# A change to a kernel

A Trainium2 kernel in raw Bass. Each change is traced through the code before it is run; then its result is given, and at the end why.

## The inputs

From the reference program:

~~~python
kernel_name = 'mk_gnn_resnorm_d1_gnn_r16_0762b3'
~~~

The reference program's inputs, by name, type and shape:

~~~text
x: float32 [512, 768]
src: int32 [16896]
dst: int32 [16896]
L0_gnn_W1: float32 [768, 6144]
L0_gnn_a_src1: float32 [8, 768]
L0_gnn_a_dst1: float32 [8, 768]
L0_gnn_b1: float32 [6144]
L0_gnn_W2: float32 [6144, 768]
L0_gnn_a_src2: float32 [1, 768]
L0_gnn_a_dst2: float32 [1, 768]
L0_gnn_b2: float32 [768]
~~~

## The kernel

This version passes the check below. Lines that stand in the diff are not repeated here, as marked.

~~~python
import concourse.bass as bass
from concourse import mybir
from contextlib import ExitStack
def gat_resnorm_kernel(nc, x, xT, src, dst, W1, as1, ad1, b1c, W2, as2, ad2, b2, out):
    f32, f32r, bf16 = mybir.dt.float32, mybir.dt.float32r, mybir.dt.bfloat16
    i32, f16 = mybir.dt.int32, mybir.dt.float16
    ALU, ACT = mybir.AluOpType, mybir.ActivationFunctionType
    N, D, H, E = 512, 768, 8, 16896
    NT, FT = N // 128, D // 128
    HALF = D // 2
    EJ = E // 128
    GROUPS = [27, 27, 26, 26, 26]
# ... lines 13 to 19 stand in the diff
    with ctx:
        def sem(name):
            s = ctx.enter_context(nc.semaphore(name))
            count[name] = 0
            return (name, s)
        def put(eng, waits, fn, done=None, by=1):
            for w in waits:
                if w is None:
                    continue
                (name, s), v = w
                if seen.get((eng, name), 0) < v:
                    seen[eng, name] = v
                    queue[eng].append(lambda e, s=s, v=v: e.wait_ge(s, v))
            if done is None:
                queue[eng].append(lambda e: fn())
                return None
            count[done[0]] += by
            queue[eng].append(lambda e: fn().then_inc(done[1], by))
            return (done, count[done[0]])
        def sb(name, shape, dt, where=ctx):
            return where.enter_context(nc.sbuf_tensor(name, shape, dt))
        V, A, G, T, S = nc.vector, nc.scalar, nc.gpsimd, nc.tensor, nc.sync
        xTh = sb("xTh", [128, FT, N], f32r)
        xTl = sb("xTl", [128, FT, N], f32r)
        CT = sb("CT", [128, NT, N], f32)
        Mk = sb("Mk", [128, NT, N], bf16)
        Wr = sb("Wr", [128, NR, D], f32)
        W2h = sb("W2h", [128, N2, D], f32r)
        W2l = sb("W2l", [128, N2, D], f32r)
        h32 = sb("h32", [128, 2, D], f32)
        hh = sb("hh", [128, NT, D], f32r)
        hl = sb("hl", [128, NT, D], f32r)
        abc = sb("abc", [128, 2, 2, D], f32)
        rb = sb("rb", [128, N], f32)
        idn = sb("idn", [128, 128], f32)
        oner = sb("oner", [128, 128], f32r)
        b1s = sb("b1s", [128, H * FT], f32)
        asd = sb("asd", [128, 2, 2, NT], f32)
        amx = sb("amx", [128, NT], f32)
        zm = sb("zm", [128, NT], f32)
        mc = sb("mc", [128, NT], f32)
        junk = sb("junk", [128, D], bf16)
        with ExitStack() as c1:
            W1h = sb("W1h", [128, FT, D], f32r, c1)
            W1l = sb("W1l", [128, FT, D], f32r, c1)
        c2 = ctx.enter_context(ExitStack())
        xr = sb("xr", [128, NT, D], f32, c2)
        res = sb("res", [128, NT, D], f32, c2)
        b2b = sb("b2b", [128, D], f32, c2)
        a2b = sb("a2b", [128, 2, D], f32, c2)
        st6 = sb("st6", [128, NT, 2, 6], f32, c2)
        mv = sb("mv", [128, NT, 2], f32, c2)
        rs = sb("rs", [128, NT, 2], f32, c2)
# ... lines 73 to 79 stand in the diff
            t2 = sb("t2", [128, EJ], i32, c3)
            t3 = sb("t3", [128, EJ], i32, c3)
# ... lines 82 to 87 stand in the diff
            ohs = sb("ohs", [128, OHR, 256], bf16, c3)
            ji = sb("ji", [128, 2, 2, N], i32, c3)
            jf = sb("jf", [128, 2, 2, N], i32, c3)
            cnt = sb("cnt", [128, 2, 2, N], i32, c3)
# ... lines 92 to 101 stand in the diff
            return [(O[t][:, 0:512], 0, 512), (O[4 + t // 2][:, 256 * (t % 2):256 * (t % 2) + 256], 512, 768)]
        ring = {"k": 0, "rel": [None, None]}
        def bank():
# ... lines 105 to 141 stand in the diff
        def split_w2(h, k):
            n, m = load_raw(W2[D * h + 128 * k:D * h + 128 * k + 128, :])
            q = w2["n"] % N2
            w2["n"] += 1
            mh = put("act", [m, w2["free"][q]], lambda: A.copy(W2h[:, q, :], Wr[:, n, :]), s_w2h)
            ml = put("pool", [m, mh, w2["free"][q]],
                     lambda: G.tensor_tensor(W2l[:, q, :], Wr[:, n, :], W2h[:, q, :].bitcast(f32), ALU.subtract), s_w2l)
            raw["free"][n] = ml
            w2_m[h, k] = (q, [mh, ml])
        abc_m, as_done = {}, {}
        def load_abc(h):
            abc_m[h] = [
                put("sp", [as_done.get(h - 2)],
                    lambda a=a, i=i: S.dma_start(abc[:, h % 2, i, :], a[h:h + 1, :].broadcast_to([128, D])),
                    s_abc[2 * (h % 2) + i], 16)
                for i, a in enumerate((as1, ad1))]
        m_io = put("pool", [], lambda: G.iota(ioi[:, :], pattern=[[1, N]], base=0, channel_multiplier=0), s_io)
        m_oner = put("pool", [], lambda: G.memset(oner[:, :].bitcast(f32), 1.0), s_cst)
        m_z = put("pool", [], lambda: G.memset(idn[:, :], 0.0), s_cst)
        m_idn = put("pool", [m_z], lambda: G.affine_select(
            out=idn[:, :], in_=idn[:, :], compare_op=ALU.not_equal, fill=1.0, base=0,
            pattern=[[-1, 128]], channel_multiplier=1), s_cst)
        m_iof = put("dve", [m_io], lambda: V.tensor_copy(iof[:, :], ioi[:, :]), s_iof)
        m_df = put("dve", [m_dst], lambda: V.tensor_copy(df[:, :], di[:, :]), s_key)
        put("dve", [m_src], lambda: V.tensor_scalar(t1[:, :], si[:, :], 127, None, ALU.bitwise_and), s_key)
        m_t2 = put("dve", [], lambda: V.tensor_scalar(t2[:, :], si[:, :], 1, 128, ALU.logical_shift_right, ALU.bitwise_and), s_key)
# ... lines 168 to 177 stand in the diff
        for k in range(FT):
# ... lines 179 to 185 stand in the diff
                m_ji[g] = put("act", [m_grp[g], m_jf.get(g - 2)],
                              lambda b=b: A.copy(ji[:, g % 2, b, :], O[2 * (g % 2) + b][:, :]), s_ji)
            to = cnt if g == 0 else jf
            m_jf[g] = None
            put("dve", [m_ji[g], m_cnt.get(g - 1)], lambda: V.tensor_scalar(
# ... lines 191 to 246 stand in the diff
                mk = put("pe", [rel, m, m_idn], lambda t=t: T.transpose(
                    bk[:, 128 * t:128 * t + 128], col[:, t:t + 1].broadcast_to([128, 128]), idn[:, :]),
                    s_bc if t == NT - 1 else None)
            return k, bk, mk
        def scores_1(h):
            par = h % 2
# ... lines 253 to 266 stand in the diff
                out=mc[:, :], in0=zm[:, :], scalar=SLOPE, in1=zm[:, :], op0=ALU.mult, op1=ALU.max), s_mc)
            for t in range(NT):
                mL[t] = put("dve", [mL[t]], lambda t=t: V.scalar_tensor_tensor(
                    out=L[:, t, :], in0=L[:, t, :], scalar=SLOPE, in1=L[:, t, :], op0=ALU.mult, op1=ALU.max), s_lk)
            P_m[h] = (mL, mm)
        def scores_2(h):
            mL, mm = P_m[h]
            km, bm, m_m = bcast(mc, mm)
            exps = []
            for t in range(NT):
                ms = put("dve", [mL[t], m_m], lambda t=t: V.tensor_tensor(L[:, t, :], L[:, t, :], bm[:, :], ALU.subtract), s_sub)
                exps.append(put("act", [ms], lambda t=t: A.activation(L[:, t, :], L[:, t, :], ACT.Exp), s_exp))
            ring["rel"][km] = ms
            P_m[h] = []
            for t in range(NT):
                mp = put("dve", [exps[t]], lambda t=t: V.scalar_tensor_tensor(
                    out=L[:, t, :], in0=L[:, t, :], scalar=1.0, in1=CT[:, t, :], op0=ALU.min, op1=ALU.mult), s_P)
                mh = put("act", [mp, A_done.get(h - 1)], lambda t=t: A.copy(Ph[:, t, :], L[:, t, :]), s_Ph)
# ... lines 285 to 297 stand in the diff
        y_m = {}
        def stage_A(h, c):
            k, bk, rel = bank()
            for t in range(NT):
                passes = ((hh, Ph, [hh_m[h, t], P_m[h][t][0]]), (hh, Pl, [P_m[h][t][1]]), (hl, Ph, [hl_m[h, t]]))
                for p, (ha, pa, ws) in enumerate(passes):
                    m = put("pe", [rel, *ws], lambda ha=ha, pa=pa, t=t, p=p: T.matmul(
                        bk[:, :], ha[:, t, 128 * c:128 * c + 128], pa[:, t, :],
# ... lines 306 to 418 stand in the diff
        outv = out.rearrange("(t p) f -> p t f", p=128)
        mr_m = {}
# ... lines 421 to 430 stand in the diff
            for i, (ob, lo, hi) in enumerate(pieces):
                mr = put("dve", [m, m_dn, m_xb, hl_m[H, d]], lambda d=d, ob=ob, lo=lo, hi=hi: V.scalar_tensor_tensor(
                    out=res[:, d, lo:hi], in0=ob, scalar=dn[:, d, 0:1], in1=xr[:, d, lo:hi], op0=ALU.mult, op1=ALU.add), s_res)
            mr_m[d] = mr
            for i in range(2):
                ms = put("dve", [mr], lambda d=d, i=i: V.bn_stats(st6[:, d, i, :], res[:, d, HALF * i:HALF * i + HALF]), s_st)
            mm = put("dve", [ms], lambda d=d: V.bn_aggr(mv[:, d, :], st6[:, d, :, :]), s_mv)
            mv1 = put("dve", [mm], lambda d=d: V.tensor_scalar(rs[:, d, 1:2], mv[:, d, 1:2], LN_EPS, None, ALU.add), s_mv)
            m1 = put("act", [mv1], lambda d=d: A.activation(rs[:, d, 0:1], rs[:, d, 1:2], ACT.Sqrt), s_rs)
            m2 = put("dve", [m1], lambda d=d: V.reciprocal(rs[:, d, 1:2], rs[:, d, 0:1]), s_mv)
            mf = put("dve", [m2], lambda d=d: V.tensor_scalar(
                res[:, d, :], res[:, d, :], mv[:, d, 0:1], rs[:, d, 1:2], ALU.subtract, ALU.mult), s_fin)
            last = put("sp", [mf], lambda d=d: S.dma_start(outv[:, d, :], res[:, d, :]), s_out, 16)
        queue["sp"].append(lambda e: e.wait_ge(last[0][1], last[1]))
        with nc.Block() as block:
            def run(name):
                def body(e):
                    for step in queue[name]:
                        step(e)
                return body
            block.sync(run("sp"))
            block.scalar(run("act"))
            block.vector(run("dve"))
            block.gpsimd(run("pool"))
            block.tensor(run("pe"))
def kernel(**inputs):
    import numpy as np
    import concourse.bacc as bacc
    from concourse import mybir as mb
    from concourse.bass_utils import run_bass_kernel_spmd
    nc = bacc.Bacc("TRN2", target_bir_lowering=False, num_devices=1)
    p = "L0_gnn_"
    x = np.asarray(inputs["x"])
    b1 = np.asarray(inputs[p + "b1"])
    given = [("x", x), ("xT", x.T), ("src", inputs["src"]), ("dst", inputs["dst"]), ("W1", inputs[p + "W1"]),
             ("as1", inputs[p + "a_src1"]), ("ad1", inputs[p + "a_dst1"]), ("b1c", b1.reshape(48, 128).T),
             ("W2", inputs[p + "W2"]), ("as2", inputs[p + "a_src2"]), ("ad2", inputs[p + "a_dst2"]),
             ("b2", inputs[p + "b2"])]
    arrays, args = {}, []
    for name, a in given:
        a = np.ascontiguousarray(np.asarray(a))
        arrays[f"in_{name}"] = a
        args.append(nc.dram_tensor(f"in_{name}", a.shape, mb.dt.from_np(a.dtype), kind="ExternalInput").ap())
    o = nc.dram_tensor("out_0", (512, 768), mb.dt.float32, kind="ExternalOutput").ap()
    gat_resnorm_kernel(nc, *args, o)
    r = run_bass_kernel_spmd(nc, [arrays], core_ids=[0])
    return r.results[0]["out_0"]
~~~

## The check

Each version is built for the chip and then run in the instruction-level simulator with its race detector on. The run must end, and the outputs must be finite and agree with the reference within bounds. A version can fail by a data race, a semaphore race, a deadlock, NaN or inf, wrong values, a read of memory that it has not written, or a refusal by the build. The simulator fills memory that was never written with NaN and refuses most reads of bytes that still belong to an earlier tile.

## Change 1, to the kernel above

~~~diff
--- before.py
+++ after.py
@@ -13,7 +13,7 @@
     OHR = 8
     FIELD = 4096
     SLOPE, EPS, LN_EPS, BIG = 0.2, 1e-16, 1e-5, 1e30
-    NR, N2 = 5, 3
+    NR, N2, NY, LASTC = 5, 4, 3, 3
     queue = {"sp": [], "act": [], "dve": [], "pool": [], "pe": []}
     count, seen = {}, {}
     ctx = ExitStack()
@@ -73,7 +73,6 @@
         dn = sb("dn", [128, NT, 2], f32, c2)
         sb("pad", [128, 9216 - (2 * NT * D + 3 * D + NT * 12 + 3 * NT * 2)], f32, c2)
         with ExitStack() as c3:
-            xTr = sb("xTr", [128, FT, N], f32, c3)
             si = sb("si", [128, EJ], i32, c3)
             di = sb("di", [128, EJ], i32, c3)
             t1 = sb("t1", [128, EJ], i32, c3)
@@ -82,6 +81,9 @@
             df = sb("df", [128, EJ], f32, c3)
             uf = sb("uf", [128, EJ], f32, c3)
             wf = sb("wf", [128, EJ], f32, c3)
+            nuf = sb("nuf", [128, EJ], f32, c3)
+            nwf = sb("nwf", [128, EJ], f32, c3)
+            dist = sb("dist", [128, 2, 256], f16, c3)
             ioi = sb("ioi", [128, N], i32, c3)
             iof = sb("iof", [128, N], f16, c3)
             ohd = sb("ohd", [128, OHR, N], bf16, c3)
@@ -92,10 +94,11 @@
         L = sb("L", [128, NT, N], f32)
         Ph = sb("Ph", [128, NT, N], f32r)
         Pl = sb("Pl", [128, NT, N], f32r)
-        y = sb("y", [128, 2, N], f32)
-        ex = sb("ex", [128, 2, N], f32)
+        y2 = sb("y2", [128, N], f32)
         gh = sb("gh", [128, FT, N], f32r)
         gl = sb("gl", [128, FT, N], f32r)
+        ys = [L[:, 0, :], L[:, 1, :], y2[:, :]]
+        exs = [L[:, 2, :], L[:, 3, :]]
         O = [ctx.enter_context(nc.psum_tensor(f"O{i}", [128, 512], f32)) for i in range(6)]
         R = [ctx.enter_context(nc.psum_tensor(f"R{i}", [128, 512], f32)) for i in range(2)]
         def Ocols(t):
@@ -105,37 +108,37 @@
             k = ring["k"] % 2
             ring["k"] += 1
             return k, R[k], ring["rel"][k]
-        s_edge, s_xT, s_b1, s_out = sem("s_edge"), sem("s_xT"), sem("s_b1"), sem("s_out")
+        s_edge, s_b1, s_out = sem("s_edge"), sem("s_b1"), sem("s_out")
         s_edg2 = sem("s_edg2")
         s_wr = [sem(f"s_wr{i}") for i in range(NR)]
         s_abc = [sem(f"s_abc{i}") for i in range(4)]
         s_xr, s_b2, s_a2 = sem("s_xr"), sem("s_b2"), [sem("s_a20"), sem("s_a21")]
         s_io, s_cst, s_iof, s_key = sem("s_io"), sem("s_cst"), sem("s_iof"), sem("s_key")
-        s_oh, s_hist, s_ji, s_jf, s_cnt, s_CT = (sem(n) for n in ("s_oh", "s_hist", "s_ji", "s_jf", "s_cnt", "s_CT"))
+        s_ds, s_os, s_oh, s_hist, s_ji, s_jf, s_cnt, s_CT = (sem(n) for n in ("s_ds", "s_os", "s_oh", "s_hist", "s_ji", "s_jf", "s_cnt", "s_CT"))
         s_CTt, s_mk = sem("s_CTt"), sem("s_mk")
-        s_xh, s_xl, s_w1h, s_w1l, s_w2h, s_w2l = (sem(n) for n in ("s_xh", "s_xl", "s_w1h", "s_w1l", "s_w2h", "s_w2l"))
+        s_w1d, s_xh, s_xl, s_w1h, s_w1l, s_w2h, s_w2l = (sem(n) for n in ("s_w1d", "s_xh", "s_xl", "s_w1h", "s_w1l", "s_w2h", "s_w2l"))
         s_B, s_h32, s_hh, s_hl, s_asd = (sem(n) for n in ("s_B", "s_h32", "s_hh", "s_hl", "s_asd"))
-        s_lk, s_bc, s_amx, s_zm, s_mc, s_L, s_sub, s_exp = (sem(n) for n in ("s_lk", "s_bc", "s_amx", "s_zm", "s_mc", "s_L", "s_sub", "s_exp"))
+        s_sm, s_lk, s_bc, s_amx, s_zm, s_mc, s_L, s_sub, s_exp = (sem(n) for n in ("s_sm", "s_lk", "s_bc", "s_amx", "s_zm", "s_mc", "s_L", "s_sub", "s_exp"))
         s_P, s_Ph, s_Pl, s_den, s_rb0, s_rb = (sem(n) for n in ("s_P", "s_Ph", "s_Pl", "s_den", "s_rb0", "s_rb"))
         s_A, s_y, s_ex, s_em, s_g, s_gh, s_gl, s_C = (sem(n) for n in ("s_A", "s_y", "s_ex", "s_em", "s_g", "s_gh", "s_gl", "s_C"))
         s_xb, s_D, s_dn, s_res, s_st, s_mv, s_rs, s_fin = (sem(n) for n in ("s_xb", "s_D", "s_dn", "s_res", "s_st", "s_mv", "s_rs", "s_fin"))
         m_src = put("sp", [], lambda: S.dma_start(si[:, :], src.rearrange("(p j) -> p j", p=128)), s_edge, 16)
         m_dst = put("sp", [], lambda: S.dma_start(di[:, :], dst.rearrange("(p j) -> p j", p=128)), s_edg2, 16)
-        m_xT = put("sp", [], lambda: S.dma_start(xTr[:, :, :], xT.rearrange("(t p) n -> p t n", p=128)), s_xT, 16)
         m_b1 = put("sp", [], lambda: S.dma_start(b1s[:, :], b1c), s_b1, 16)
         raw = {"n": 0, "free": [None] * NR}
-        def load_raw(rows):
+        def load_raw(rows, width=D):
             n = raw["n"] % NR
             raw["n"] += 1
-            m = put("sp", [raw["free"][n]], lambda: S.dma_start(Wr[:, n, :], rows), s_wr[n], 16)
+            m = put("sp", [raw["free"][n]], lambda: S.dma_start(Wr[:, n, 0:width], rows), s_wr[n], 16)
             return n, m
         w1_m, w2_m = {}, {}
         B_done, C_done, A_done = {}, {}, {}
-        def split_w1(h, k):
+        def split_w1(h, k, low="pool"):
             n, m = load_raw(W1[128 * k:128 * k + 128, D * h:D * h + D])
             mh = put("act", [m, B_done.get(h - 1)], lambda: A.copy(W1h[:, k, :], Wr[:, n, :]), s_w1h)
-            ml = put("pool", [m, mh, B_done.get(h - 1)],
-                     lambda: G.tensor_tensor(W1l[:, k, :], Wr[:, n, :], W1h[:, k, :].bitcast(f32), ALU.subtract), s_w1l)
+            eng = G if low == "pool" else V
+            ml = put(low, [m, mh, B_done.get(h - 1)],
+                     lambda: eng.tensor_tensor(W1l[:, k, :], Wr[:, n, :], W1h[:, k, :].bitcast(f32), ALU.subtract), s_w1l if low == "pool" else s_w1d)
             raw["free"][n] = ml
             w1_m[h, k] = [mh, ml]
         w2 = {"n": 0, "free": [None] * N2}
@@ -168,10 +171,13 @@
         m_t3 = put("dve", [], lambda: V.tensor_scalar(t3[:, :], si[:, :], 7, 1, ALU.logical_shift_right, ALU.bitwise_and), s_key)
         put("dve", [m_t2], lambda: V.tensor_tensor(uf[:, :], t1[:, :], t2[:, :], ALU.add), s_key)
         m_key = put("dve", [m_t3], lambda: V.tensor_scalar(wf[:, :], t3[:, :], float(FIELD - 1), 1.0, ALU.mult, ALU.add), s_key)
+        m_nu = put("dve", [m_key], lambda: V.tensor_scalar(nuf[:, :], uf[:, :], -1.0, None, ALU.mult), s_key)
+        m_nw = put("dve", [m_key], lambda: V.tensor_scalar(nwf[:, :], wf[:, :], -1.0, None, ALU.mult), s_key)
         def split_x(k):
-            mh = put("act", [m_xT], lambda: A.copy(xTh[:, k, :], xTr[:, k, :]), s_xh)
-            ml = put("pool", [mh, m_xT], lambda: G.tensor_tensor(
-                xTl[:, k, :], xTr[:, k, :], xTh[:, k, :].bitcast(f32), ALU.subtract), s_xl)
+            n, m = load_raw(xT[128 * k:128 * k + 128, :], N)
+            mh = put("act", [m], lambda: A.copy(xTh[:, k, :], Wr[:, n, 0:N]), s_xh)
+            ml = raw["free"][n] = put("pool", [mh, m], lambda: G.tensor_tensor(
+                xTl[:, k, :], Wr[:, n, 0:N], xTh[:, k, :].bitcast(f32), ALU.subtract), s_xl)
             return mh, ml
         load_abc(0)
         x_m = []
@@ -179,7 +185,7 @@
             x_m.append(split_x(k))
             split_w1(0, k)
         hist = {}
-        j = 0
+        j, m_act = 0, [None, None]
         m_ji, m_jf, m_cnt, m_grp = {}, {}, {}, {}
         def decode(g):
             for b in range(2):
@@ -191,56 +197,63 @@
                 to[:, 0, :, :], ji[:, g % 2, :, :], FIELD - 1, None, ALU.bitwise_and), s_jf)
             m_jf[g] = put("dve", [], lambda: V.tensor_scalar(
                 to[:, 1, :, :], ji[:, g % 2, :, :], 12, None, ALU.logical_shift_right), s_jf)
-            if g:
+            if 0 < g < len(GROUPS) - 1:
                 m_cnt[g] = put("pool", [m_jf[g], m_jf[0], m_cnt.get(g - 1)], lambda: G.tensor_tensor(
                     cnt[:, :, :, :], cnt[:, :, :, :], jf[:, :, :, :], ALU.add), s_cnt)
         for g, size in enumerate(GROUPS):
             for b in range(size):
                 r = j % OHR
-                put("dve", [m_iof, m_df, hist.get(j - OHR)], lambda r=r, j=j: V.tensor_scalar(
+                m_oh = put("dve", [m_iof, m_df, hist.get(j - OHR)], lambda r=r, j=j: V.tensor_scalar(
                     ohd[:, r, :], iof[:, :], df[:, j:j + 1], None, ALU.is_equal), s_oh)
-                m_oh = put("dve", [m_key], lambda r=r, j=j: V.tensor_scalar(
-                    ohs[:, r, :], iof[:, 0:256], uf[:, j:j + 1], wf[:, j:j + 1], ALU.is_equal, ALU.mult), s_oh)
+                if j % 3 == 2:
+                    z = (j // 3) % 2
+                    m_ds = put("act", [m_iof, m_nw, m_act[z]], lambda z=z, j=j: A.activation(
+                        dist[:, z, :], iof[:, 0:256], ACT.Abs, bias=nuf[:, j:j + 1], scale=1.0), s_ds)
+                    m_os = m_act[z] = put("act", [m_ds, hist.get(j - OHR)], lambda z=z, r=r, j=j: A.activation(
+                        ohs[:, r, :], dist[:, z, :], ACT.Relu, bias=wf[:, j:j + 1], scale=nwf[:, j:j + 1]), s_os)
+                else:
+                    m_os = put("dve", [m_key], lambda r=r, j=j: V.tensor_scalar(
+                        ohs[:, r, :], iof[:, 0:256], uf[:, j:j + 1], wf[:, j:j + 1], ALU.is_equal, ALU.mult), s_oh)
                 for q in range(2):
-                    hist[j] = put("pe", [m_oh, m_ji.get(g - 2)], lambda r=r, q=q, g=g, b=b, size=size: T.matmul(
+                    hist[j] = put("pe", [m_oh, m_os, m_ji.get(g - 2)], lambda r=r, q=q, g=g, b=b, size=size: T.matmul(
                         O[2 * (g % 2) + q][:, :], ohs[:, r, 128 * q:128 * q + 128], ohd[:, r, :],
                         start=(b == 0), stop=(b == size - 1)), s_hist)
                 j += 1
                 if b == 8 and g:
                     decode(g - 1)
             m_grp[g] = hist[j - 1]
+        sm_m, L_free = {}, [None, None]
         hl_m, hh_m, h32_free, asd_m, P_m, rb_m = {}, {}, [None, None], {}, {}, {}
-        pl_m, gh_m, gl_m, y_free, ex_free = {}, {}, {}, [None, None], [None, None]
-        def split_h(h, t, slot, get, a_ap, m_a):
-            mhh = put("act", slot + [A_done.get(h - 1)], lambda: A.copy(hh[:, t, :], get), s_hh)
-            par = h % 2
+        pl_m, gh_m, gl_m, y_free, ex_free = {}, {}, {}, [None] * NY, [None, None]
+        def sums_h(h, t, ready, get, a_ap, m_a):
             for i in range(2):
-                m = put("dve", slot + [m_a[i], A_done.get(h - 1) if i == 0 else as_done.get("junk")], lambda i=i: V.tensor_tensor_reduce(
-                    out=(hl[:, t, :], junk[:, :])[i], in0=get, in1=a_ap[:, i, :], op0=ALU.mult, op1=ALU.add, scale=1.0, scalar=0.0,
-                    accum_out=asd[:, par, i, t:t + 1]), s_asd)
-            asd_m[h] = m
-            as_done[h] = as_done["junk"] = m
-            mhl = put("dve", [mhh, m, A_done.get(h - 1)], lambda: V.tensor_tensor(
+                m = put("dve", [ready, m_a[i], as_done.get("junk")], lambda i=i: V.tensor_tensor_reduce(
+                    out=junk[:, :], in0=get, in1=a_ap[:, i, :], op0=ALU.mult, op1=ALU.add, scale=1.0, scalar=0.0,
+                    accum_out=asd[:, h % 2, i, t:t + 1]), s_asd)
+                as_done["junk"] = m
+            asd_m[h] = as_done[h] = m
+        def split_h(h, t, ready, get):
+            hh_m[h, t] = put("act", [ready, A_done.get(h - 1)], lambda: A.copy(hh[:, t, :], get), s_hh)
+            hl_m[h, t] = put("dve", [hh_m[h, t], A_done.get(h - 1)], lambda: V.tensor_tensor(
                 hl[:, t, :], get, hh[:, t, :].bitcast(f32), ALU.subtract), s_hl)
-            hh_m[h, t], hl_m[h, t] = mhh, mhl
-            return mhl
-        def stage_B(h, t):
-            ev = []
-            for c in range(2):
-                k, bk, rel = bank()
-                for f in range(FT):
-                    passes = ((xTh, W1h), (xTh, W1l), (xTl, W1h))
-                    for p, (xa, wa) in enumerate(passes):
-                        m = put("pe", [rel, *x_m[f], *w1_m[h, f]], lambda bk=bk, c=c, xa=xa, wa=wa, f=f, p=p: T.matmul(
-                            bk[:, 0:HALF], xa[:, f, 128 * t:128 * t + 128], wa[:, f, HALF * c:HALF * c + HALF],
-                            start=(f == 0 and p == 0), stop=(f == FT - 1 and p == 2)),
-                            s_B if (f == FT - 1 and p == 2) else None)
-                B_done[h] = m
-                e = put("act", [m, h32_free[t % 2]], lambda bk=bk, c=c: A.copy(
-                    h32[:, t % 2, HALF * c:HALF * c + HALF], bk[:, 0:HALF]), s_h32)
-                ring["rel"][k] = e
-                ev.append(e)
-            h32_free[t % 2] = split_h(h, t, [e], h32[:, t % 2, :], abc[:, h % 2, :, :], abc_m[h])
+        h32_m = {}
+        def half_B(h, t, c):
+            k, bk, rel = bank()
+            for f in range(FT):
+                for p, (xa, wa) in enumerate(((xTh, W1h), (xTh, W1l), (xTl, W1h))):
+                    end = f == FT - 1 and p == 2
+                    m = put("pe", [rel, *x_m[f], w1_m[h, f][0], w1_m[h, f][1] if p else None],
+                            lambda xa=xa, wa=wa, f=f, p=p, end=end: T.matmul(
+                                bk[:, 0:HALF], xa[:, f, 128 * t:128 * t + 128], wa[:, f, HALF * c:HALF * c + HALF],
+                                start=(f == 0 and p == 0), stop=end), s_B if end else None)
+            B_done[h] = m
+            h32_m[h, t] = ring["rel"][k] = put("act", [m, h32_free[t % 2]], lambda: A.copy(
+                h32[:, t % 2, HALF * c:HALF * c + HALF], bk[:, 0:HALF]), s_h32)
+        def sums_B(h, t):
+            sums_h(h, t, h32_m[h, t], h32[:, t % 2, :], abc[:, h % 2, :, :], abc_m[h])
+        def split_B(h, t):
+            split_h(h, t, h32_m[h, t], h32[:, t % 2, :])
+            h32_free[t % 2] = hl_m[h, t]
         def bcast(col, m):
             k, bk, rel = bank()
             for t in range(NT):
@@ -253,14 +266,14 @@
             ks, bs, ms = bcast(asd[:, par, 0, :], asd_m[h])
             kd, bd, md = bcast(asd[:, par, 1, :], asd_m[h])
             for t in range(NT):
-                m = put("dve", [ms, m_mk, A_done.get(h - 1)], lambda t=t: V.tensor_tensor_reduce(
+                m = put("dve", [ms, m_mk[t], A_done.get(h - 1)], lambda t=t: V.tensor_tensor_reduce(
                     out=Pl[:, t, :], in0=bs[:, :], in1=Mk[:, t, :], op0=ALU.add, op1=ALU.max, scale=1.0, scalar=-3e38,
                     accum_out=amx[:, t:t + 1]), s_amx)
             ring["rel"][ks] = m
             mz = put("dve", [m], lambda: V.tensor_tensor(zm[:, :], amx[:, :], asd[:, par, 1, :], ALU.add), s_zm)
             mL = []
             for t in range(NT):
-                mL.append(put("act", [md, m_CT, pl_m.get(h - 1)], lambda t=t: A.activation(
+                mL.append(put("act", [md, m_CT, *L_free], lambda t=t: A.activation(
                     L[:, t, :], bd[:, :], ACT.Identity, bias=asd[:, par, 0, t:t + 1], scale=1.0), s_L))
             ring["rel"][kd] = mL[-1]
             mm = put("dve", [mz], lambda: V.scalar_tensor_tensor(
@@ -285,13 +298,15 @@
                 pl_m[h] = put("pool", [mp, mh, A_done.get(h - 1)], lambda t=t: G.tensor_tensor(
                     Pl[:, t, :], L[:, t, :], Ph[:, t, :].bitcast(f32), ALU.subtract), s_Pl)
                 P_m[h].append((mh, pl_m[h]))
+            sm = None
+            for a, b in ((0, 1), (2, 3), (0, 2)):
+                sm = put("pool", [P_m[h][a][0], P_m[h][b][0], sm], lambda a=a, b=b: G.tensor_tensor(
+                    L[:, a, :], L[:, a, :], L[:, b, :], ALU.add), s_sm)
+            sm_m[h] = sm
         def denom(h):
             k, bk, rel = bank()
-            for t in range(NT):
-                for i, p in enumerate((Ph, Pl)):
-                    m = put("pe", [rel, P_m[h][t][i], m_oner], lambda t=t, i=i, p=p: T.matmul(
-                        bk[:, :], oner[:, :], p[:, t, :], start=(t == 0 and i == 0), stop=(t == NT - 1 and i == 1)),
-                        s_den if (t == NT - 1 and i == 1) else None)
+            m = put("pe", [rel, sm_m[h], m_oner], lambda: T.matmul(
+                bk[:, :], oner[:, :].bitcast(f32), L[:, 0, :], start=True, stop=True), s_den)
             m0 = put("dve", [m], lambda: V.tensor_scalar(rb[:, :], bk[:, :], EPS, None, ALU.add), s_rb0)
             ring["rel"][k] = m0
             rb_m[h] = put("dve", [m0], lambda: V.reciprocal(rb[:, :], rb[:, :]), s_rb)
@@ -306,113 +321,150 @@
                         start=(t == 0 and p == 0), stop=(t == NT - 1 and p == 2)),
                         s_A if (t == NT - 1 and p == 2) else None)
             A_done[h] = m
-            i = c % 2
-            my = put("dve", [m, rb_m[h], y_free[i]], lambda: V.tensor_tensor(y[:, i, :], bk[:, :], rb[:, :], ALU.mult), s_y)
+            my = put("dve", [m, rb_m[h], y_free[c % NY]], lambda: V.tensor_tensor(ys[c % NY], bk[:, :], rb[:, :], ALU.mult), s_y)
             ring["rel"][k] = my
             col = h * FT + c
-            y_m[h, c] = put("act", [my, m_b1, ex_free[i]], lambda: A.activation(
-                ex[:, i, :], y[:, i, :], ACT.Exp, bias=b1s[:, col:col + 1], scale=1.0), s_ex)
+            y_m[h, c] = put("act", [my, m_b1, ex_free[c % 2]], lambda: A.activation(
+                exs[c % 2], ys[c % NY], ACT.Exp, bias=b1s[:, col:col + 1], scale=1.0), s_ex)
         def elu(h, c):
-            i = c % 2
+            yt, et = ys[c % NY], exs[c % 2]
             col = h * FT + c
-            me = put("dve", [y_m[h, c]], lambda: V.tensor_scalar(ex[:, i, :], ex[:, i, :], 1.0, 1.0, ALU.min, ALU.subtract), s_em)
+            me = put("dve", [y_m[h, c]], lambda: V.tensor_scalar(et, et, 1.0, 1.0, ALU.min, ALU.subtract), s_em)
             mg = put("dve", [me, m_b1], lambda: V.scalar_tensor_tensor(
-                out=y[:, i, :], in0=y[:, i, :], scalar=b1s[:, col:col + 1], in1=ex[:, i, :], op0=ALU.add, op1=ALU.max), s_g)
-            ex_free[i] = mg
-            gh_m[h, c] = put("act", [mg, C_done.get((h - 1, c))], lambda: A.copy(gh[:, c, :], y[:, i, :]), s_gh)
-            gl_m[h, c] = put("pool", [mg, gh_m[h, c], C_done.get((h - 1, c))], lambda: G.tensor_tensor(
-                gl[:, c, :], y[:, i, :], gh[:, c, :].bitcast(f32), ALU.subtract), s_gl)
-            y_free[i] = gl_m[h, c]
-        def stage_C(h, c):
+                out=yt, in0=yt, scalar=b1s[:, col:col + 1], in1=et, op0=ALU.add, op1=ALU.max), s_g)
+            ex_free[c % 2] = L_free[1] = mg
+            gh_m[h, c] = put("act", [mg, C_done.get((h - 1, c))], lambda: A.copy(gh[:, c, :], yt), s_gh)
+        def elu_low(h, c):
+            gl_m[h, c] = put("dve", [gh_m[h, c], C_done.get((h - 1, c))], lambda: V.tensor_tensor(
+                gl[:, c, :], ys[c % NY], gh[:, c, :].bitcast(f32), ALU.subtract), s_gl)
+            y_free[c % NY] = L_free[0] = gl_m[h, c]
+        PIECES = [[p for t in (0, 1) for p in [(t, *Ocols(t)[1])]], [(0, *Ocols(0)[0])], [(1, *Ocols(1)[0])],
+                  [p for t in (2, 3) for p in [(t, *Ocols(t)[1])]], [(2, *Ocols(2)[0])], [(3, *Ocols(3)[0])]]
+        bank_m = {}
+        def stage_C(h, c, only=None):
             q, ws = w2_m[h, c]
             for p, (ga, wa) in enumerate(((gh, W2h), (gh, W2l), (gl, W2h))):
-                for t in range(NT):
-                    for i, (ob, lo, hi) in enumerate(Ocols(t)):
+                for n, group in enumerate(PIECES):
+                    for t, ob, lo, hi in group:
+                        if only not in (None, n):
+                            continue
                         first, last = (h == 0 and c == 0 and p == 0), (h == H - 1 and c == FT - 1 and p == 2)
-                        end = p == 2 and t == NT - 1 and i == 1
-                        m = put("pe", [*ws, gh_m[h, c], gl_m[h, c] if p == 2 else None, m_mk],
-                                lambda ga=ga, wa=wa, t=t, ob=ob, lo=lo, hi=hi, i=i, first=first, last=last: T.matmul(
+                        m = put("pe", [ws[0], ws[1] if p else None, gh_m[h, c], gl_m[h, c] if p == 2 else None, m_mk[NT - 1]],
+                                lambda ga=ga, wa=wa, t=t, ob=ob, lo=lo, hi=hi, first=first, last=last: T.matmul(
                                     ob, ga[:, c, 128 * t:128 * t + 128], wa[:, q, lo:hi],
-                                    start=first and (i == 0 or t % 2 == 0), stop=last, skip_group_check=True),
-                                s_C if end else None)
-            C_done[h, c] = m
-            w2["free"][q] = m
-        for h in range(H + 1):
-            if h < H:
+                                    start=first and (hi - lo == 512 or t % 2 == 0), stop=last, skip_group_check=True),
+                                s_C if p == 2 and (t, ob, lo, hi) is group[-1] and only in (n, None) and (only == n or n == 5) else None)
+            C_done[h, c] = w2["free"][q] = m
+            if only is not None:
+                bank_m[only] = m
+        def counts_end():
+            g = len(GROUPS) - 1
+            decode(g)
+            cv = CT[:, :, :].rearrange("p (b f) n -> p f b n", f=2)
+            for i in range(2):
+                m = put("dve", [m_cnt[g - 1], m_jf[g]], lambda i=i: V.tensor_tensor(
+                    cv[:, i, :, :], cnt[:, i, :, :], jf[:, i, :, :], ALU.add), s_CT)
+            return m
+        def masks():
+            out_m = []
+            for d in range(NT):
+                for s in range(NT):
+                    m = put("pe", [m_CT, m_idn, m_ji[len(GROUPS) - 1]], lambda d=d, s=s: T.transpose(
+                        O[d][:, 128 * s:128 * s + 128], CT[:, s, 128 * d:128 * d + 128], idn[:, :]),
+                        s_CTt if s == NT - 1 else None)
+                out_m.append(put("dve", [m], lambda d=d: V.tensor_scalar(
+                    Mk[:, d, :], O[d][:, :], 0.0, -BIG, ALU.is_equal, ALU.mult), s_mk))
+            return out_m
+        def mix(h, splits):
+            for c in range(FT):
+                stage_A(h, c)
+                if c > 1:
+                    elu_low(h, c - 2)
+                if c:
+                    elu(h, c - 1)
+                if c < len(splits):
+                    splits[c][0](*splits[c][1:])
+            elu(h, FT - 1)
+            elu_low(h, FT - 2)
+            elu_low(h, FT - 1)
+        load_abc(1)
+        for t in range(NT):
+            for c in range(2):
+                half_B(0, t, c)
+            sums_B(0, t)
+            split_B(0, t)
+            if t == 0:
+                m_CT = counts_end()
+            if t == 2:
+                m_mk = masks()
+        for k in range(FT):
+            split_w1(1, k, "dve" if k % 2 else "pool")
+        scores_1(0)
+        half_B(1, 0, 0)
+        scores_2(0)
+        half_B(1, 0, 1)
+        sums_B(1, 0)
+        half_B(1, 1, 0)
+        half_B(1, 1, 1)
+        denom(0)
+        sums_B(1, 1)
+        mix(0, [(split_w2, 0, t) for t in range(N2)])
+        for h in range(1, H):
+            if h + 1 < H:
+                load_abc(h + 1)
+            for t in range(NT):
+                if h > 1 or t > 1:
+                    for c in range(2):
+                        half_B(h, t, c)
+                    sums_B(h, t)
+                split_B(h, t)
+                if h > 1:
+                    split_w2(h - 1, t)
+            stage_C(h - 1, 0)
+            scores_1(h)
+            split_w2(h - 1, 4)
+            stage_C(h - 1, 1)
+            split_w2(h - 1, 5)
+            scores_2(h)
+            for c in range(2, FT):
+                stage_C(h - 1, c)
                 if h + 1 < H:
-                    load_abc(h + 1)
-                for t in range(NT):
-                    stage_B(h, t)
-                    if h and t < N2:
-                        split_w2(h - 1, t)
-                    if h == 0 and t == 0:
-                        decode(len(GROUPS) - 1)
-                        cv = CT[:, :, :].rearrange("p (b f) n -> p f b n", f=2)
-                        put("dve", [m_cnt[len(GROUPS) - 1]], lambda: V.tensor_copy(cv[:, 0, :, :], cnt[:, 0, :, :]), s_CT)
-                        m_CT = put("dve", [], lambda: V.tensor_copy(cv[:, 1, :, :], cnt[:, 1, :, :]), s_CT)
-                    if h == 0 and t == 2:
-                        for d in range(NT):
-                            for s in range(NT):
-                                m = put("pe", [m_CT, m_idn, m_ji[len(GROUPS) - 1]], lambda d=d, s=s: T.transpose(
-                                    O[d][:, 128 * s:128 * s + 128], CT[:, s, 128 * d:128 * d + 128], idn[:, :]),
-                                    s_CTt if s == NT - 1 else None)
-                            m_mk = put("dve", [m], lambda d=d: V.tensor_scalar(
-                                Mk[:, d, :], O[d][:, :], 0.0, -BIG, ALU.is_equal, ALU.mult), s_mk)
-            if h < H and h == 0:
-                scores_1(0)
-                scores_2(0)
-                for k in range(FT):
-                    split_w1(1, k)
-                denom(0)
-            if h:
-                for c in range(FT):
-                    stage_C(h - 1, c)
-                    if h < H:
-                        if c == 0:
-                            scores_1(h)
-                        if c == 1:
-                            scores_2(h)
-                        if h + 1 < H and c >= 3:
-                            split_w1(h + 1, c - 3)
-                    if c + N2 < FT:
-                        split_w2(h - 1, c + N2)
-                if h < H:
-                    denom(h)
-            if h < H:
-                for c in range(FT):
-                    stage_A(h, c)
-                    if c:
-                        elu(h, c - 1)
-                    if h and h + 1 < H and c >= 2 and c - 2 < 3:
-                        split_w1(h + 1, c + 1)
-                elu(h, FT - 1)
-                if h == H - 1:
-                    for t in range(N2):
-                        split_w2(h, t)
+                    split_w1(h + 1, c - 2)
+            denom(h)
+            if h + 1 < H:
+                mix(h, [(split_w1, h + 1, 4), (split_w1, h + 1, 5)])
+            else:
+                mix(h, [(split_w2, h, t) for t in range(N2)])
         b7 = B_done[H - 1]
         m_xr = put("sp", [b7], lambda: S.dma_start(xr[:, :, :], x.rearrange("(t p) f -> p t f", p=128)), s_xr, 16)
         m_b2 = put("sp", [b7], lambda: S.dma_start(b2b[:, :], b2.unsqueeze(0).broadcast_to([128, D])), s_b2, 16)
         m_a2 = [put("sp", [b7], lambda i=i, a=a: S.dma_start(a2b[:, i, :], a[0:1, :].broadcast_to([128, D])), s_a2[i], 16)
                 for i, a in enumerate((as2, ad2))]
+        for c in range(LASTC):
+            stage_C(H - 1, c)
+            if c + 4 < FT:
+                split_w2(H - 1, c + 4)
         for t in range(NT):
             m_xb = put("dve", [m_xr, m_b2], lambda t=t: V.tensor_tensor(xr[:, t, :], xr[:, t, :], b2b[:, :], ALU.add), s_xb)
-        hdone = C_done[H - 1, FT - 1]
-        evs = []
-        for t in range(NT):
-            for ob, lo, hi in Ocols(t):
-                e = put("act", [hdone, b7], lambda t=t, ob=ob, lo=lo, hi=hi: A.copy(res[:, t, lo:hi], ob), s_h32)
-            evs.append(e)
-            split_h(H, t, [e], res[:, t, :], a2b, m_a2)
+        evs = {}
+        for n in range(6):
+            for c in range(LASTC, FT):
+                stage_C(H - 1, c, only=n)
+            if n in (0, 3):
+                continue
+            t = {1: 0, 2: 1, 4: 2, 5: 3}[n]
+            for (ob, lo, hi), nn in zip(Ocols(t), (n, 3 * (t // 2))):
+                evs[t] = put("act", [bank_m[nn], b7], lambda t=t, ob=ob, lo=lo, hi=hi: A.copy(res[:, t, lo:hi], ob), s_h32)
+            sums_h(H, t, evs[t], res[:, t, :], a2b, m_a2)
+            split_h(H, t, evs[t], res[:, t, :])
         scores_1(H)
         scores_2(H)
+        m_sq = put("act", [m_idn], lambda: A.activation(rs[:, 0, 0:1], idn[:, 0:1], ACT.Sqrt), s_rs)
         kd, bd, rel = bank()
-        for t in range(NT):
-            for i, p in enumerate((Ph, Pl)):
-                for d in range(NT):
-                    m = put("pe", [rel, P_m[H][t][i]], lambda t=t, i=i, p=p, d=d: T.matmul(
-                        bd[:, 2 * d:2 * d + 2], p[:, t, 128 * d:128 * d + 128], oner[:, 0:2],
-                        start=(t == 0 and i == 0 and d == 0), stop=(t == NT - 1 and i == 1), skip_group_check=True),
-                        s_den if (t == NT - 1 and i == 1 and d == NT - 1) else None)
+        for d in range(NT):
+            m = put("pe", [rel, sm_m[H], m_oner], lambda d=d: T.matmul(
+                bd[:, 2 * d:2 * d + 2], L[:, 0, 128 * d:128 * d + 128], oner[:, 0:2].bitcast(f32),
+                start=(d == 0), stop=True, skip_group_check=True), s_den if d == NT - 1 else None)
         dnf = dn[:, :, :].rearrange("p t c -> p (t c)")
         m0 = put("dve", [m], lambda: V.tensor_scalar(dnf, bd[:, 0:2 * NT], EPS, None, ALU.add), s_dn)
         m_dn = put("dve", [m0], lambda: V.reciprocal(dnf, dnf), s_dn)
@@ -421,10 +473,10 @@
         for d in range(NT):
             pieces = [(O[d][:, 0:512], 0, 512), (O[4 + d % 2][:, 0:256], 512, 768)]
             for t in range(NT):
-                for p, (pa, ha, ws) in enumerate(((Ph, hh, [hh_m[H, t]]), (Pl, hh, []), (Ph, hl, [hl_m[H, t]]))):
+                for p, (pa, ha, ws) in enumerate(((Ph, hh, [hh_m[H, t], P_m[H][t][0]]), (Pl, hh, [P_m[H][t][1]]), (Ph, hl, [hl_m[H, t]]))):
                     for i, (ob, lo, hi) in enumerate(pieces):
                         end = t == NT - 1 and p == 2
-                        m = put("pe", [evs[-1], mr_m.get(d - 2), *ws], lambda d=d, t=t, p=p, pa=pa, ha=ha, ob=ob, lo=lo, hi=hi, i=i, end=end: T.matmul(
+                        m = put("pe", [evs[NT - 1], mr_m.get(d - 2), *ws], lambda d=d, t=t, p=p, pa=pa, ha=ha, ob=ob, lo=lo, hi=hi, i=i, end=end: T.matmul(
                             ob, pa[:, t, 128 * d:128 * d + 128], ha[:, t, lo:hi],
                             start=(t == 0 and p == 0), stop=end),
                             s_D if end and i == 1 else None)
~~~

### Trace

1. The hunks, in order.
 - Constants: N2 3 to 4, new NY=3 and LASTC=3. `xTr` goes; `nuf`, `nwf`, `dist` come. `y`/`ex` become `y2` plus views of L.
 - Semaphores: `s_xT` goes; `s_ds`, `s_os`, `s_w1d`, `s_sm` come. `load_raw` takes a width; `split_w1` may use DVE; `split_x` uses the Wr ring.
 - Counts: every third `ohs` is built by ACT; the last group's counts are added into CT by DVE.
 - `split_h`/`stage_B` are split into `sums_h`, `split_h`, `half_B`, `sums_B`, `split_B`. The denominator is one fp32 matmul on a Pool sum held in L[:,0].
 - `elu_low` moves to DVE; `stage_C` walks `PIECES` with an optional `only`; `counts_end`, `masks`, `mix` and a new main order follow.
 - Tail: banks are finished one by one with `bank_m`, an early Sqrt is issued, and the denominator uses L[:,0].

2. Space. Permanent buffers up to `junk`: 24576 (xTh, xTl) + 8192 + 4096 + 15360 + 24576 (W2h, W2l with four slots) + 6144 + 24576 (hh, hl) + 12288 + 2048 + 1024 + 192 + 64 + 48 + 1536 = 124720 bytes. The c1/c2 region adds 36864, giving 161584. L, Ph, Pl are 24576, y2 is 2048, gh and gl are 24576, for 212784. The limit by the Trainium skill's SBUF page is about 208 KiB = 212992. The four-slot W2 adds 6144 and y2 in place of the removed y/ex gives 6144 back. It fits. c3 is 46240 bytes, below the 51200 beside it.

3. Does a later tenant of the c3 bytes arrive too soon? L's first writer on ACT waits `m_CT`, which follows `m_cnt[g-1]` and `m_jf[g]`, the latter behind the last `hist`. PE waits `m_os` before each `hist`, so dist, nuf, nwf and ohs are finished too. The first Pl write is on DVE after `m_mk[t]`. gh and gl come later still. Closed.

4. Key logic on ACT: Abs(i - u), then Relu(-w*dist + w). Distance 0 gives w, distance 1 gives 0, larger gives a negative value cut to 0. w is 1 or 4096, exact in bf16. `m_nw` follows `m_nu` on DVE under the same `s_key`, so the wait covers both. Closed.

5. L as y/ex. `my` for c=0 writes L[:,0] after `rb_m`, which follows the PE read of L[:,0]; that read follows `sm`. The first `exs[0]` write follows `my`. The next head's L write waits `*L_free`, the last `elu_low` and last `mg`. In `mix`, stage_A(3) needs `y_free[0]` from elu_low(0), issued at c=2. Stage_A(2) needs `ex_free[0]` from elu(0), issued at c=1. No cycle.

6. W1 and h32. `split_w1(1,k)` waits `B_done[0]`; PE waits low halves for p>0 only, and p=0 uses xTh and W1h. `half_B(1,0,*)` and `half_B(1,1,*)` fill slots 0 and 1; `split_B(1,0)` and `split_B(1,1)` come before t=2 reuses slot 0. Closed.

7. PSUM start flags in `stage_C`: groups 0 and 3 hold the 256-column pieces. For bank 4, t=0 has start set and t=1 does not, so t=1 overwrites its cleared columns. This matches the PSUM page of the Trainium skill on `first_mm`.

8. Who increments `s_C`? The line is `s_C if p == 2 and (t, ob, lo, hi) is group[-1] and only in (n, None) and (only == n or n == 5) else None`. `group[-1]` is a tuple stored in `PIECES`. The loop `for t, ob, lo, hi in group` unpacks it, and `(t, ob, lo, hi)` builds a fresh tuple from variables. `is` compares identity, and the stored tuple is alive, so the new one is another object. The condition is False for n=0, for n=5 with `only=None`, and for every `only=n` call.

9. Consequence: `done` is None, so `put` appends `lambda e: fn()` and returns None. `C_done[h, c] = w2["free"][q] = m` stores None, and `bank_m[only] = m` stores None. `put` skips None waits, so there is no deadlock; the protection is simply absent.

10. Does another wait supply the order? Trip one: stage_C(0,0) reads slot q=0, then `scores_1(1)` issues PE transposes, and ACT waits `md` before the L writes. MATMULs complete in program order, as the tensor engine page states, so ACT's copy of split_w2(0,4) into slot 0 is ordered by accident. Trip two: stage_C(0,1) reads W2h and W2l slot 1 after those transposes. split_w2(0,5) has index 5, q=1. Its ACT copy waits only the load `m` and `w2["free"][1]`, which is None. Its place on ACT is before scores_2(1), and the latest PE result ACT waited for is `md`, earlier than stage_C(0,1). The Wr load waits only on the raw ring. Nothing orders the W2h[:, 1, :] write with the PE reads; the Pool W2l write adds only `mh`. This is a data race.

11. Tail: `evs[t] = put("act", [bank_m[nn], b7], ...)` waits None and b7 only. For n=1, ACT reads O[0] and O[4] while PE may still be issuing the c=3..5 matmuls into them. b7 precedes all of stage_C(7,*). That is a second unordered pair, on PSUM banks, and the PSUM page calls such overlap a collision.

12. Other spots: `m_sq` writes rs[:,0,0:1] on ACT and m1 rewrites it later on the same engine; a strict FIFO keeps the order, and m2 waits for the higher count. The gh copies for the next head are ordered through PE's later stage_A. The `oner` bitcast and fp32 L are plain fp32 matmul operands.

13. Weighing: the missing `s_C` increment is certain from the text and leaves W2 slot 1 unprotected already during head 1, then the O banks at the end. Values may come out wrong too, but the detector would meet the unordered accesses first. The forecast is a data race.

Verdict before the run: it fails with a data race (chance of passing: 4 in 100).

### Result

The version failed with a data race.

~~~text
RaceCondition: Single-core race (core 0)
WRITE(W2h) without proper synchronization with prior op READ(W2h) which is Pool instruction #36, but this WRITE is only synchronized with Pool instructions through #35.
Prior Instruction I-2983 :  PL TensorTensor wait:S[s_w2h]>=2 out=[dt.float32r@W2l_set+768:[[3072, 128], [1, 768]]] in=[dt.float32@Wr_set+3072:[[3840, 128], [1, 768]], dt.float32@W2h_set+768:[[3072, 128], [1, 768]]] op=AluOpType.subtract  update:S[s_w2l]++1
Current Instruction I-680 : ACT TensorCopy wait:S[s_wr3]>=80 out=[dt.float32r@W2h_set+768:[[3072, 128], [1, 768]]] in=[dt.float32@Wr_set+2304:[[3840, 128], [1, 768]]]  update:S[s_w2h]++1
~~~

## Trying a fix

Steps 8 to 10 found it: `is group[-1]` never holds, so `w2["free"][1]` is None when I-680, split_w2(0,5) on ACT, overwrites W2h slot 1. The missing `s_C` wait would also cover Pool #36, I-2983, through PE's wait for W2l. Restoring the increment also mends step 11's `bank_m`.

~~~diff
--- before.py
+++ after.py
@@ -354,5 +354,5 @@
                                     ob, ga[:, c, 128 * t:128 * t + 128], wa[:, q, lo:hi],
                                     start=first and (hi - lo == 512 or t % 2 == 0), stop=last, skip_group_check=True),
-                                s_C if p == 2 and (t, ob, lo, hi) is group[-1] and only in (n, None) and (only == n or n == 5) else None)
+                                s_C if p == 2 and t == group[-1][0] and only in (n, None) and (only == n or n == 5) else None)
             C_done[h, c] = w2["free"][q] = m
             if only is not None:
~~~

No group repeats a `t`, so comparing it marks exactly the last matmul of group 5 in a full call and of group n in an `only` call. C_done, the W2 slots and bank_m then carry real counts, all emitted before their waits, so no cycle arises, and no space is added. The remaining risk is a fault hidden later, chiefly the same-engine rewrite of rs after `m_sq` or the in-place Pool sums in L; a pass is more likely. Chance of passing: 77 in 100.

The patched version failed with a data race.

~~~text
RaceCondition: Single-core race (core 0)
WRITE(rs) without proper synchronization with prior op WRITE(rs) which is Activation instruction #513, but this WRITE is only synchronized with Activation instructions through #512.
Prior Instruction I-1415 : ACT Activation wait:S[s_cst]>=3 out=[dt.float32@rs_set:[[8, 128], [1, 1]]] in=[dt.float32@idn_set:[[128, 128], [1, 1]], 0, 1, 0] func=ActivationFunctionType.Sqrt  update:S[s_rs]++1
Current Instruction I-1417 : ACT Activation wait:S[s_mv]>=2 out=[dt.float32@rs_set:[[8, 128], [1, 1]]] in=[dt.float32@rs_set+1:[[8, 128], [1, 1]], 0, 1, 0] func=ActivationFunctionType.Sqrt  update:S[s_rs]++1
~~~

### A second try, on top of the first

The first cause held: the run no longer reports W2h and reaches the tail, where a fault hidden before now shows. I-1415 is `m_sq`, ACT instruction #513. It writes rs[:, 0, 0:1] and raises `s_rs` to 1. I-1417 is `m1` for d=0: it writes the same element and waits only for `mv1`, `s_mv` at 2. No DVE instruction behind `mv1` waits on `s_rs`, so ACT is synchronized with itself only through #512. Step 12 trusted queue order, which the detector does not accept between these two ACT writes. The line that added `m_sq` set it off. The repair has to make `m1` wait for `m_sq`; this keeps the early Sqrt and its target. For d above 0 the elements differ, and `seen` drops the repeated wait.

~~~diff
--- before.py
+++ after.py
@@ -489,5 +489,5 @@
             mm = put("dve", [ms], lambda d=d: V.bn_aggr(mv[:, d, :], st6[:, d, :, :]), s_mv)
             mv1 = put("dve", [mm], lambda d=d: V.tensor_scalar(rs[:, d, 1:2], mv[:, d, 1:2], LN_EPS, None, ALU.add), s_mv)
-            m1 = put("act", [mv1], lambda d=d: A.activation(rs[:, d, 0:1], rs[:, d, 1:2], ACT.Sqrt), s_rs)
+            m1 = put("act", [mv1, m_sq], lambda d=d: A.activation(rs[:, d, 0:1], rs[:, d, 1:2], ACT.Sqrt), s_rs)
             m2 = put("dve", [m1], lambda d=d: V.reciprocal(rs[:, d, 1:2], rs[:, d, 0:1]), s_mv)
             mf = put("dve", [m2], lambda d=d: V.tensor_scalar(
~~~

ACT waits until `s_rs` reaches 1 before the first `m1`, so the Sqrt of `m_sq` has completed. That Sqrt stands earlier in the same queue and depends on nothing after it, so the wait cannot deadlock. Later `m1` writes touch other elements, and `m2` still waits for a higher count. Only the short tail after this point is unchecked for races; wrong values remain possible but unlikely. Chance of passing: 93 in 100.

The patched version passed the check.

The patched version passed, which confirms both repairs together; it was not run on a chip. The first try's run shows that the W2h report is gone, and it passed the O copies, which wait through `bank_m`, without a report. Both lines cure and keep the change. A wait for `m_sq` on `mv1` would order the writes too, through DVE.

## Why change 1 failed

The rule for the first fault comes from the code: `is` compares identity, and `put` skips None waits, so a condition that never holds removes the orderings without an error. In the starting kernel, `end = p == 2 and t == NT - 1 and i == 1` chose the signalling matmul.

The rule for the second comes from the run: the detector wants a completion wait or an explicit drain even between two writes of one element by one engine, PE's matmuls apart. Before the change `m_sq` did not exist, and each `m1` wrote an element of its own.

A chip is exposed to the first fault too (not run): ACT can overwrite slot 1 while PE still reads it, and the final copies of O can overlap matmuls, which the Trainium skill's PSUM page calls a collision. No run here shows whether a chip could land the two writes of `rs` out of order.

The trace in hindsight. The forecast was right. Steps 8 to 10 decided it and hold. Step 10 named the PE reads; the message names a Pool read of W2h, lost through the same missing wait. The space sums recount to 212784 and 46240 bytes.

Step 12 fails for this check: "a strict FIFO keeps the order" was refuted by the first try's run, which stopped at the two writes of `rs`. Step 11's second fault, the O copies without a PE wait, follows from the code. No message named it, and in the patched version `bank_m` holds real marks.

To carry over. When a change rewrites the condition that decides which instruction carries a semaphore increment, evaluate it for each loop case and count the increments; where the helper skips None waits, a condition that is never true removes all its orderings without a build error or deadlock. When a change adds a second write to an element, even on the same engine, look for a wait on the first one's completion.
